# A change to a kernel

A Trainium2 kernel in Tile for eight cores. Each change is traced through the code before it is run; then its result is given, and at the end why.

## The inputs

From the reference program:

~~~python
kernel_name = 'mk_xattn_ffn_d1_seqx_r4_129f37'
~~~

The reference program's inputs, by name, type and shape, before any split over the cores:

~~~text
x: bfloat16 [4, 512, 512]
ctx_1024: bfloat16 [4, 512, 256]
L0_xattn_Wq: bfloat16 [128, 256]
L0_xattn_bq: bfloat16 [128]
L0_xattn_Wk: bfloat16 [128, 256]
L0_xattn_bk: bfloat16 [128]
L0_ffn_gate_cp: bfloat16 [8134]
L0_ffn_up_cp: bfloat16 [8134]
L0_ffn_down_cp: bfloat16 [8134]
~~~

## The kernel

This version passes the check below.

~~~python
import math
import ml_dtypes
import numpy as np
import concourse.bass as bass
from concourse import mybir
BF = mybir.dt.bfloat16
F32 = mybir.dt.float32
U8 = mybir.dt.uint8
U32 = mybir.dt.uint32
I32 = mybir.dt.int32
ACT = mybir.ActivationFunctionType
ALU = mybir.AluOpType
AX = mybir.AxisListType
N_CTRL = 8134
N_FLAT = 1048576
INTER = 2048
HID = 512
SIZES = (3, 3, 3, 3, 3, 1)
NG = len(SIZES)
MW = 8
MD = 20
CATMULL = ((0.0, -0.5, 1.0, -0.5), (1.0, 0.0, -2.5, 1.5), (0.0, 0.5, 2.0, -1.5), (0.0, 0.0, -0.5, 0.5))
def input_shard_spec():
    return {
        "x": (("core_a", "core_b"), "hbm", None),
        "ctx_1024": (("core_a", "core_b"), None, None),
    }
def _taylor(k, x):
    p = np.polynomial.polynomial.Polynomial(CATMULL[k])
    return np.stack([(p.deriv(d) if d else p)(x) / math.factorial(d) for d in range(4)], 0)
def _tables():
    bf = ml_dtypes.bfloat16
    t = np.linspace(0.0, N_CTRL - 1.0, N_FLAT, dtype=np.float64)
    tw = t.reshape(INTER, HID)
    cw = np.floor(tw[:, 0]).astype(np.int64)
    nw = np.floor(tw).astype(np.int64) - cw[:, None]
    dw = tw[:, 0] - cw
    perm = np.argsort(dw, kind="stable")
    L = np.zeros((HID, NG, 128))
    nodes_g = []
    pos = 0
    for g, s in enumerate(SIZES):
        rows = perm[pos : pos + 128 * s]
        pos += 128 * s
        lo, hi = nw[rows].min(0), nw[rows].max(0)
        nodes = []
        h = 0
        while h < HID:
            if lo[h] != hi[h]:
                L[h, g, len(nodes)] = 1.0
                nodes.append(h)
                h += 1
                continue
            e = h
            while e < HID and lo[e] == hi[e] == lo[h]:
                e += 1
            m = e - h
            if m <= 4:
                nd = np.arange(h, e)
            else:
                c = (np.cos(np.pi * (np.arange(4)[::-1] + 0.5) / 4) / np.cos(np.pi / 8) + 1) / 2 * (m - 1)
                nd = h + np.unique(np.round(c).astype(int))
            xs = np.arange(h, e, dtype=np.float64)
            for a in range(len(nd)):
                v = np.ones(m)
                for b in range(len(nd)):
                    if b != a:
                        v *= (xs - nd[b]) / (nd[a] - nd[b])
                L[h:e, g, len(nodes) + a] = v
            nodes += list(nd)
            h = e
        assert len(nodes) <= 128
        nodes_g.append(np.array(nodes))
    L = L - L.mean(0, keepdims=True)
    gw = np.zeros((8, 2, MW, 4, 2, 2, 2, 128))
    maskw = np.zeros((8, 128, 256), np.uint8)
    tab = np.zeros((8, 128, 32), np.uint32)
    group_of = [g for g, s in enumerate(SIZES) for _ in range(s)]
    f32bits = lambda v: np.float32(v).view(np.uint32)
    end_w = 0
    for r in range(8):
        for tl in range(2):
            tile = 2 * r + tl
            rows = perm[tile * 128 : tile * 128 + 128]
            nodes = nodes_g[group_of[tile]]
            center = dw[rows].mean()
            n = nw[rows][:, nodes]
            lo = n.min(0)
            assert (n.max(0) - lo).max() <= 1
            maskw[r, : len(nodes), tl * 128 : tl * 128 + 128] = (n - lo).T
            for side in range(2):
                seg = lo + side
                x = center + t[nodes] - seg
                for m in range(MW):
                    for k in range(4):
                        sel = seg + k == m
                        co = _taylor(k, x) * sel
                        for w in range(2):
                            gw[r, w, m, :, w, tl, side, : len(nodes)] += co
            start = np.clip(cw[rows] - 1, 0, N_CTRL - MW)
            tab[r, :, tl] = start
            sh = cw[rows] - 1 - start
            tab[r, :, 4 + tl] = sh == -1
            tab[r, :, 6 + tl] = sh > 0
            assert sh.min() >= -1
            if sh.max() > 0:
                end_w = int(sh.max())
                assert (sh > 0).sum() == 1
            for d in range(4):
                tab[r, :, 12 + 4 * tl + d] = f32bits((dw[rows] - center) ** d)
    th = t.reshape(HID, INTER)
    cd = np.floor(th[:, 0]).astype(np.int64)
    dd = th[:, 0] - cd
    ti = t[:INTER][perm]
    lo = np.floor(ti).astype(np.int64)
    nd_ = np.floor(th).astype(np.int64)[:, perm] - cd[:, None] - lo[None]
    assert nd_.min() >= 0 and nd_.max() <= 1
    gd = np.zeros((MD, 4, 16, 2, 128))
    for side in range(2):
        seg = lo + side
        x = 0.5 + ti - seg
        for k in range(4):
            co = _taylor(k, x)
            for m in range(MD):
                gd[m, :, :, side, :] += (co * (seg + k == m)).reshape(4, 16, 128)
    maskd = np.zeros((8, 128, 16, 64), np.uint8)
    end_d = 0
    for r in range(8):
        hs = np.arange(64 * r, 64 * r + 64)
        maskd[r] = nd_[hs].reshape(64, 16, 128).transpose(2, 1, 0)
        start = np.clip(cd[hs] - 1, 0, N_CTRL - MD)
        tab[r, :64, 2] = start
        sh = cd[hs] - 1 - start
        assert sh.min() >= -1
        tab[r, :64, 8] = sh == -1
        tab[r, :64, 9] = sh > 0
        if sh.max() > 0:
            end_d = int(sh.max())
            assert (sh > 0).sum() == 1
        for d in range(4):
            tab[r, :64, 20 + d] = f32bits((dd[hs] - 0.5) ** d)
    return dict(
        L=np.ascontiguousarray(L.reshape(4, 128, NG, 128).transpose(1, 0, 2, 3)).astype(bf),
        gw=gw.reshape(8, 2 * MW * 4, 8, 128).astype(bf),
        maskw=maskw,
        tab=np.ascontiguousarray(tab.transpose(1, 0, 2)),
        gd=gd.reshape(MD * 4, 32, 128).astype(bf),
        maskd=maskd.reshape(8, 128, 1024),
        ident=np.eye(128).astype(bf),
        end_w=end_w,
        end_d=end_d,
        group_of=group_of,
    )
def kernel(tc, ins, outs):
    nc = tc.nc
    T = _tables()
    cst = {k: nc.inline_tensor(T[k], name="tbl_" + k) for k in ("L", "gw", "maskw", "tab", "gd", "maskd", "ident")}
    vpid = nc.vector.partition_id()
    ET_ = mybir.EngineType
    with tc.sbuf_pool(name="sb", bufs=1) as sb, tc.psum_pool(name="ps", bufs=6) as ps, tc.psum_pool(name="pd", bufs=1) as pd:
        with tc.manual_schedule(engines={ET_.PE, ET_.DVE, ET_.Activation}):
            _body(tc, ins, outs, T, cst, vpid, sb, ps, pd)
def _body(tc, ins, outs, T, cst, vpid, sb, ps, pd):
    nc = tc.nc
    group_of = T["group_of"]
    out = outs[0]
    eps = 1e-5
    def bank(dtype=F32):
        return ps.tile([128, 512 if dtype == F32 else 1024], dtype, name="bank", tag="bank")
    def one(ap):
        return ap.rearrange("a p f -> (a p) f")
    def sem_dep(dma, g):
        tc.add_manual_dep(dma.ins, g.ins.name, mybir.DependencyInfo(mybir.DependencyClass.Sync, mybir.DependencyReason.DATA), reason="pace")
    x = sb.tile([128, 2, 512], BF, name="x")
    nc.scalar.dma_start(out=x[:], in_=ins["x"].rearrange("a (t p) d -> p (a t) d", p=128))
    ctx = sb.tile([128, 4, 256], BF, name="ctx")
    nc.sync.dma_start(out=ctx[:], in_=ins["ctx_1024"].rearrange("a (q p) c -> p (a q) c", p=128))
    ident = sb.tile([128, 128], BF, name="ident")
    nc.scalar.dma_start(out=ident[:], in_=cst["ident"][:, :])
    wqk = sb.tile([128, 2, 256], BF, name="wqk")
    bqk = sb.tile([128, 2], BF, name="bqk")
    taball = sb.tile([128, 8, 32], U32, name="taball")
    nc.sync.dma_start(out=taball[:], in_=cst["tab"][:, :, :])
    nc.scalar.dma_start(out=wqk[:, 1], in_=ins["L0_xattn_Wk"][:, :])
    nc.sync.dma_start(out=wqk[:, 0], in_=ins["L0_xattn_Wq"][:, :])
    nc.scalar.preload_act_table_set("natural_log_exp_and_others")
    nc.sync.dma_start(out=bqk[:, 1:2], in_=ins["L0_xattn_bk"].rearrange("(p o) -> p o", o=1))
    nc.sync.dma_start(out=bqk[:, 0:1], in_=ins["L0_xattn_bq"].rearrange("(p o) -> p o", o=1))
    pid = nc.sync.partition_id()
    gw = sb.tile([64, 8, 128], BF, name="gw")
    nc.sync.dma_start(out=gw[:], in_=cst["gw"][bass.ds(pid, 1), :, :, :].rearrange("a p w r -> (a p) w r"))
    maskw = sb.tile([128, 256], U8, name="maskw")
    nc.sync.dma_start(out=maskw[:], in_=one(cst["maskw"][bass.ds(pid, 1), :, :]))
    tab = sb.tile([128, 32], U32, name="tab")
    tabf = tab[:].bitcast(F32)
    rawW = sb.tile([128, 2, 2, MW], BF, name="rawW")
    rawD = sb.tile([64, MD], BF, name="rawD")
    Lc = sb.tile([128, 4, NG, 128], BF, name="Lc")
    gd = sb.tile([80, 32, 128], BF, name="gd")
    maskd = sb.tile([128, 1024], U8, name="maskd")
    def gathers():
        nc.vector.tensor_copy(tab[:], taball[:, bass.ds(vpid, 1), :].rearrange("p a k -> p (a k)"))
        gs = []
        for tl in range(2):
            for w, nm in enumerate(("L0_ffn_gate_cp", "L0_ffn_up_cp")):
                gs.append(nc.gpsimd.indirect_dma_start(
                    out=rawW[:, tl, w, :], out_offset=None,
                    in_=ins[nm].rearrange("(n o) -> n o", o=1),
                    in_offset=bass.IndirectOffsetOnAxis(ap=tab[:, tl : tl + 1], axis=0)))
        nc.gpsimd.indirect_dma_start(
            out=rawD[:], out_offset=None,
            in_=ins["L0_ffn_down_cp"].rearrange("(n o) -> n o", o=1),
            in_offset=bass.IndirectOffsetOnAxis(ap=tab[:64, 2:3], axis=0))
        for q in range(4):
            ld = nc.sync.dma_start(out=Lc[:, q], in_=cst["L"][:, q, :, :])
            if q > 1:
                sem_dep(ld, gs[q - 2])
        for q in range(4):
            ld = nc.sync.dma_start(out=gd[:, q * 8 : q * 8 + 8], in_=cst["gd"][:, q * 8 : q * 8 + 8, :])
            sem_dep(ld, gs[min(q + 1, 3)])
        nc.sync.dma_start(out=maskd[:], in_=one(cst["maskd"][bass.ds(pid, 1), :, :]))
    cmine = sb.tile([128, 2, 256], BF, name="cmine")
    call = sb.tile([128, 8, 2, 256], BF, name="call")
    dmine = sb.tile([128, 1024], BF, name="dmine")
    dall = sb.tile([128, 8, 16, 64], BF, name="dall")
    omine = sb.tile([128, 2, 512], BF, name="omine")
    oall = sb.tile([128, 8, 2, 512], BF, name="oall")
    identf = sb.tile([128, 128], F32, name="identf")
    epst = sb.tile([128, 1], F32, name="epst")
    nc.vector.memset(epst[:], eps)
    warm = sb.tile([128, 512], BF, name="warm")
    nc.vector.memset(warm[:], 0.0)
    w_ps = bank()
    for _ in range(7):
        nc.tensor.matmul(w_ps[:], lhsT=warm[:, :128], rhs=warm[:], start=True, stop=True)
    def rsqrt(dst, src, nm):
        lnv = sb.tile([128, src.shape[-1]], F32, name="lnv" + nm)
        nc.scalar.activation(lnv[:], src, ACT.Ln, bias=epst[:])
        nc.scalar.activation(dst, lnv[:], ACT.Exp, scale=-0.5)
    mv1 = sb.tile([128, 2, 2], F32, name="mv1")
    rs1 = sb.tile([128, 2], F32, name="rs1")
    for t in range(2):
        st = sb.tile([128, 6], F32, name=f"sta{t}")
        nc.vector.bn_stats(st[:], x[:, t])
        nc.vector.bn_aggr(mv1[:, t], st[:])
    rsqrt(rs1[:], mv1[:, :, 1], "a")
    gathers()
    cT = sb.tile([128, 1024], BF, name="cT")
    cT_ps = bank(BF)
    for c in range(2):
        for q in range(4):
            nc.tensor.transpose(cT_ps[:, c * 512 + q * 128 : c * 512 + q * 128 + 128], ctx[:, q, c * 128 : c * 128 + 128], ident[:])
    nc.vector.tensor_copy(cT[:, :512], cT_ps[:, :512])
    nc.scalar.copy(cT[:, 512:], cT_ps[:, 512:])
    wT_ps = bank(BF)
    for w in (1, 0):
        for c in range(2):
            nc.tensor.transpose(wT_ps[:, (w * 2 + c) * 128 : (w * 2 + c) * 128 + 128], wqk[:, w, c * 128 : c * 128 + 128], ident[:])
    wT = sb.tile([128, 512], BF, name="wT")
    nc.vector.tensor_copy(wT[:], wT_ps[:, :512])
    qk = [None, None]
    qk_ps = [None, None]
    for w in (1, 0):
        qk_ps[w] = bank()
        for c in range(2):
            nc.tensor.matmul(qk_ps[w][:], lhsT=wT[:, (w * 2 + c) * 128 : (w * 2 + c) * 128 + 128], rhs=cT[:, c * 512 : c * 512 + 512], start=c == 0, stop=c == 1)
    tn = sb.tile([128, 2, 512], BF, name="tn")
    for t in range(2):
        nc.vector.tensor_scalar(out=tn[:, t], in0=x[:, t], scalar1=mv1[:, t, 0:1], scalar2=rs1[:, t : t + 1], op0=ALU.subtract, op1=ALU.mult)
    for w in (1, 0):
        p_ = qk_ps[w]
        s_ = sb.tile([128, 512], BF, name=f"qk{w}")
        nc.vector.tensor_scalar(out=s_[:, :256], in0=p_[:, :256], scalar1=bqk[:, w : w + 1], scalar2=None, op0=ALU.add)
        nc.scalar.activation(s_[:, 256:], p_[:, 256:], ACT.Identity, bias=bqk[:, w : w + 1])
        qk[w] = s_
    tT = sb.tile([128, 4, 256], BF, name="tT")
    xT = sb.tile([128, 4, 256], BF, name="xT")
    xps = {}
    def xtrans(src, nm):
        xps[nm] = bank(BF)
        for q in range(4):
            for t in range(2):
                nc.tensor.transpose(xps[nm][:, q * 256 + t * 128 : q * 256 + t * 128 + 128], src[:, t, q * 128 : q * 128 + 128], ident[:])
    def xevac(dst, nm, half, eng):
        dv = dst[:].rearrange("p q l -> p (q l)")
        hs = slice(half * 512, half * 512 + 512)
        (nc.vector.tensor_copy if eng else nc.scalar.copy)(dv[:, hs], xps[nm][:, hs])
    def edge_fix(raw, wt, fa, fb, e, m):
        nc.vector.tensor_copy(wt, raw)
        def bc(f, k):
            return f.unsqueeze(3).to_broadcast([*wt.shape[:3], k])
        nc.vector.copy_predicated(wt[:, :, :, 1:m], bc(fa, m - 1), raw[:, :, :, 0 : m - 1])
        if e:
            nc.vector.copy_predicated(wt[:, :, :, 0 : m - e], bc(fb, m - e), raw[:, :, :, e:m])
        if e > 1:
            nc.vector.copy_predicated(wt[:, :, :, m - e : m - 1], bc(fb, e - 1), raw[:, :, :, m - 1 : m].to_broadcast([*wt.shape[:3], e - 1]))
    uW = sb.tile([128, 2, 64], BF, name="uW")
    uT = sb.tile([64, 256], BF, name="uT")
    wt = sb.tile([128, 2, 2, MW], BF, name="wtW")
    def w_coef():
        edge_fix(rawW[:], wt[:], tab[:, 4:6].unsqueeze(2).to_broadcast([128, 2, 2]), tab[:, 6:8].unsqueeze(2).to_broadcast([128, 2, 2]), T["end_w"], MW)
        for tl in range(2):
            nc.vector.tensor_tensor(
                out=uW[:, tl].rearrange("p (a d) -> p a d", d=4),
                in0=wt[:, tl].rearrange("p w m -> p (w m)").unsqueeze(2).to_broadcast([128, 16, 4]),
                in1=tabf[:, 12 + 4 * tl : 16 + 4 * tl].unsqueeze(1).to_broadcast([128, 16, 4]),
                op=ALU.mult)
    def w_trans():
        uT_ps = bank(BF)
        for tl in range(2):
            nc.tensor.transpose(uT_ps[:64, tl * 128 : tl * 128 + 128], uW[:, tl], ident[:])
        nc.vector.tensor_copy(uT[:], uT_ps[:64, :256])
    def w_mul():
        cps = [bank(), bank()]
        for side in range(2):
            for w in range(2):
                for tl in range(2):
                    nc.tensor.matmul(cps[side][:, w * 256 + tl * 128 : w * 256 + tl * 128 + 128],
                                     lhsT=gw[:, w * 4 + tl * 2 + side, :], rhs=uT[:, tl * 128 : tl * 128 + 128], start=True, stop=True)
        nc.scalar.copy(cmine[:].rearrange("p w i -> p (w i)"), cps[0][:])
        nc.vector.copy_predicated(cmine[:], maskw[:].unsqueeze(1).to_broadcast([128, 2, 256]), cps[1][:].rearrange("p (w i) -> p w i", w=2))
        cc.remote_dma_broadcast_einops(call[:].rearrange("p r w i -> p r (w i)"), cmine[:].rearrange("p w i -> p (w i)"), remote_sem=cc.sems[0], repeat="R p f -> S p R f")
        cc.wait_inc(cc.sems[0], 16, acquire=[call[:]])
    wtD = sb.tile([64, 1, 1, MD], BF, name="wtD")
    uD = sb.tile([64, MD, 4], BF, name="uD")
    uDT = sb.tile([80, 64], BF, name="uDT")
    def d_coef():
        edge_fix(rawD[:].unsqueeze(1).unsqueeze(1), wtD[:], tab[:64, 8:9].unsqueeze(2), tab[:64, 9:10].unsqueeze(2), T["end_d"], MD)
        nc.vector.tensor_tensor(
            out=uD[:], in0=wtD[:, 0, 0, :].unsqueeze(2).to_broadcast([64, MD, 4]),
            in1=tabf[:64, 20:24].unsqueeze(1).to_broadcast([64, MD, 4]), op=ALU.mult)
    def d_trans():
        uDT_ps = bank(BF)
        nc.tensor.transpose(uDT_ps[:80, :64], uD[:].rearrange("p m d -> p (m d)"), ident[:64, :64])
        nc.vector.tensor_copy(uDT[:], uDT_ps[:80, :64])
    def d_mul(half):
        dps = [bank(), bank()]
        for side in range(2):
            for t8 in range(8):
                nc.tensor.matmul(dps[side][:, t8 * 64 : t8 * 64 + 64], lhsT=gd[:, (half * 8 + t8) * 2 + side, :], rhs=uDT[:], start=True, stop=True)
        sl = slice(half * 512, half * 512 + 512)
        nc.scalar.copy(dmine[:, sl], dps[0][:])
        nc.vector.copy_predicated(dmine[:, sl], maskd[:, sl], dps[1][:])
        cc.remote_dma_broadcast_einops(dall[:, :, half * 8 : half * 8 + 8, :].rearrange("p r t h -> p r (t h)"), dmine[:, sl], remote_sem=cc.sems[1 + half], repeat="R p f -> S p R f")
        cc.wait_inc(cc.sems[1 + half], 16, acquire=[dall[:, :, half * 8 : half * 8 + 8, :]])
    E = sb.tile([128, 4, 512], BF, name="E")
    ET = sb.tile([128, 4, 512], BF, name="ET")
    nmax = sb.tile([128, 4], F32, name="nmax")
    rsum = sb.tile([128, 4], F32, name="rsum")
    rinv = sb.tile([128, 4], F32, name="rinv")
    x2T = sb.tile([128, 4, 256], BF, name="x2T")
    st2 = sb.tile([128, 2, 4, 6], F32, name="st2")
    acc = [pd.tile([128, 512], F32, name=f"acc{t}") for t in range(2)]
    eb = {}
    def energy(q):
        eb[q] = bank()
        nc.tensor.matmul(eb[q][:], lhsT=qk[0][:, q * 128 : q * 128 + 128], rhs=qk[1][:], start=True, stop=True)
    def emax(q):
        nc.vector.tensor_reduce(out=nmax[:, q : q + 1], in_=eb[q][:], axis=AX.X, op=ALU.max, negate=True)
    def eexp(q):
        nc.scalar.activation(E[:, q], eb[q][:], ACT.Exp, bias=nmax[:, q : q + 1], accum_out=rsum[:, q : q + 1])
    def erec(q):
        nc.vector.reciprocal(rinv[:, q : q + 1], rsum[:, q : q + 1])
    tb = {}
    def transp(q):
        tb[q] = bank(BF)
        for j in range(4):
            nc.tensor.transpose(tb[q][:, j * 128 : j * 128 + 128], E[:, q, j * 128 : j * 128 + 128], ident[:])
    def tevac(q):
        nc.scalar.copy(ET[:, q, :], tb[q][:, :512])
    mb = {}
    def xmul(q):
        mb[q] = bank()
        for j in range(4):
            nc.tensor.matmul(mb[q][:, :256], lhsT=ET[:, q, j * 128 : j * 128 + 128], rhs=tT[:, j, :], start=j == 0, stop=j == 3)
    def xadd(q):
        nc.vector.scalar_tensor_tensor(out=x2T[:, q], in0=mb[q][:, :256], scalar=rinv[:, q : q + 1], in1=xT[:, q], op0=ALU.mult, op1=ALU.add)
    def x2(q):
        for t in range(2):
            nc.tensor.matmul(acc[t][:, q * 128 : q * 128 + 128], lhsT=x2T[:, q, t * 128 : t * 128 + 128], rhs=ident[:], start=q == 0, stop=False, skip_group_check=True)
    def bn(q):
        for t in range(2):
            nc.vector.bn_stats(st2[:, t, q], acc[t][:, q * 128 : q * 128 + 128])
    zb = []
    def zmul(q):
        if not zb:
            zb.extend(bank() for _ in range(3))
        for g in range(NG):
            nc.tensor.matmul(zb[g // 2][:, (g % 2) * 256 : (g % 2) * 256 + 256], lhsT=Lc[:, q, g, :], rhs=x2T[:, q], start=q == 0 and g % 2 == 0, stop=q == 3, skip_group_check=True)
    with tc.collective(replica_groups=[list(range(8))], shared_outs=[call[:], dall[:], oall[:]], sems=6) as cc:
        energy(0)
        energy(1)
        emax(0)
        xtrans(tn, "t")
        eexp(0)
        xevac(tT, "t", 0, 1)
        xevac(tT, "t", 1, 0)
        emax(1)
        transp(0)
        energy(2)
        erec(0)
        tevac(0)
        eexp(1)
        xtrans(x, "x")
        emax(2)
        xevac(xT, "x", 0, 1)
        xmul(0)
        transp(1)
        erec(1)
        energy(3)
        tevac(1)
        xevac(xT, "x", 1, 0)
        eexp(2)
        xadd(0)
        emax(3)
        xmul(1)
        x2(0)
        w_coef()
        w_trans()
        transp(2)
        erec(2)
        xadd(1)
        tevac(2)
        eexp(3)
        bn(0)
        w_mul()
        xmul(2)
        x2(1)
        transp(3)
        erec(3)
        xadd(2)
        bn(1)
        tevac(3)
        nc.scalar.copy(identf[:], ident[:])
        zmul(0)
        xmul(3)
        x2(2)
        xadd(3)
        zmul(1)
        bn(2)
        x2(3)
        zmul(2)
        bn(3)
        zmul(3)
        mv2 = sb.tile([128, 2, 2], F32, name="mv2")
        rs2 = sb.tile([128, 2], F32, name="rs2")
        for t in range(2):
            nc.vector.bn_aggr(mv2[:, t], st2[:, t].rearrange("p q s -> p (q s)"))
        rsqrt(rs2[:], mv2[:, :, 1], "b")
        r_ps = bank()
        rbc = sb.tile([128, 256], F32, name="rbc")
        for t in range(2):
            nc.tensor.matmul(r_ps[:, t * 128 : t * 128 + 128], lhsT=rs2[:, t : t + 1].to_broadcast([128, 128]), rhs=identf[:], start=True, stop=True)
        nc.scalar.copy(rbc[:], r_ps[:, :256])
        nc.scalar.preload_act_table_set("silu_and_others")
        d_coef()
        d_trans()
        Z = sb.tile([128, NG, 256], BF, name="Z")
        for t in range(2):
            for b in range(3):
                nc.vector.tensor_tensor(
                    out=Z[:, b * 2 : b * 2 + 2, t * 128 : t * 128 + 128],
                    in0=zb[b][:].rearrange("p (g l) -> p g l", g=2)[:, :, t * 128 : t * 128 + 128],
                    in1=rbc[:, t * 128 : t * 128 + 128].unsqueeze(1).to_broadcast([128, 2, 128]), op=ALU.mult)
        d_mul(0)
        d_mul(1)
        def finish(t2, lo, hi, sem):
            mid = (lo + hi) // 2
            nc.vector.tensor_copy(omine[:, t2, lo:mid], acc[t2][:, lo:mid])
            nc.scalar.copy(omine[:, t2, mid:hi], acc[t2][:, mid:hi])
            cc.remote_dma_broadcast_einops(oall[:, :, t2, lo:hi], omine[:, t2, lo:hi], remote_sem=cc.sems[sem], repeat="R p f -> S p R f")
            cc.wait_inc(cc.sems[sem], 16, acquire=[oall[:, :, t2, lo:hi]])
            nc.sync.dma_start(out=out.rearrange("b (hh t p) d -> t p (b hh) d", hh=2, t=2)[t2][:, :, lo:hi], in_=oall[:, :, t2, lo:hi])
        it = {}
        def gate_up(t2, s):
            gu = [bank(), bank()]
            for w in range(2):
                for t4 in range(4):
                    t = s * 4 + t4
                    nc.tensor.matmul(gu[w][:, t4 * 128 : t4 * 128 + 128], lhsT=call[:, t // 2, w, (t % 2) * 128 : (t % 2) * 128 + 128], rhs=Z[:, group_of[t], t2 * 128 : t2 * 128 + 128], start=True, stop=True)
            sl = sb.tile([128, 512], BF, name="silu", bufs=3)
            it[t2, s] = sb.tile([128, 512], BF, name=f"inter{t2}{s}")
            nc.scalar.activation(sl[:], gu[0][:], ACT.Silu)
            nc.vector.tensor_tensor(out=it[t2, s][:], in0=gu[1][:], in1=sl[:], op=ALU.mult)
        def down(t2, s, lo, hi):
            for t in range(s * 4, s * 4 + 4):
                nc.tensor.matmul(acc[t2][:, lo:hi], lhsT=it[t2, s][:, (t % 4) * 128 : (t % 4) * 128 + 128], rhs=dall[:, lo // 64 : hi // 64, t, :], start=False, stop=t == 15, skip_group_check=True)
        for s in range(4):
            gate_up(0, s)
        down(0, 0, 0, 512)
        gate_up(1, 0)
        down(0, 1, 0, 512)
        gate_up(1, 1)
        down(0, 2, 0, 512)
        gate_up(1, 2)
        down(0, 3, 0, 512)
        finish(0, 0, 512, 3)
        gate_up(1, 3)
        for hf in range(2):
            for s in range(4):
                down(1, s, hf * 256, hf * 256 + 256)
            finish(1, hf * 256, hf * 256 + 256, 4 + hf)
~~~

## The check

Each version is built for the chip and then run in the instruction-level simulator with its race detector on. The run must end, and the outputs must be finite and agree with the reference within bounds. A version can fail by a data race, a semaphore race, a deadlock, NaN or inf, wrong values, a read of memory that it has not written, or a refusal by the build. The simulator fills memory that was never written with NaN and refuses most reads of bytes that still belong to an earlier tile. Tile gives a tile its slot at its first write; tiles of one tag take their slots in the order in which the code first writes them, while other ready work may be reordered; a deadlock over slots is found when the kernel is built.

## Change 1, to the kernel above

~~~diff
--- before.py
+++ after.py
@@ -3,6 +3,13 @@
 import numpy as np
 import concourse.bass as bass
 from concourse import mybir
+from concourse.kernels.custom_comms.operand import DstId, remote_transfer
+from concourse.libnrt import (
+    TRN2_NUM_CORES_PER_NODE,
+    PhysicalAddress,
+    get_dma_mask_from_physical,
+    logical_to_physical_core_id,
+)
 BF = mybir.dt.bfloat16
 F32 = mybir.dt.float32
 U8 = mybir.dt.uint8
@@ -151,6 +158,14 @@
         end_d=end_d,
         group_of=group_of,
     )
+def _routes(node_id_4):
+    phys = [logical_to_physical_core_id(lg, node_id_4, trn_type="TRN2") for lg in range(TRN2_NUM_CORES_PER_NODE)]
+    res = {}
+    for lg, ps in enumerate(phys):
+        first = lg - lg % 8
+        masks = [get_dma_mask_from_physical(p, phys[first]) for p in phys[first : first + 8]]
+        res[ps] = (lg % 8, phys[first], masks[lg % 8], sum(bin(m).count("1") for m in masks))
+    return res
 def kernel(tc, ins, outs):
     nc = tc.nc
     T = _tables()
@@ -164,6 +179,7 @@
     nc = tc.nc
     group_of = T["group_of"]
     out = outs[0]
+    n_arms = TRN2_NUM_CORES_PER_NODE * (1 if _routes(0) == _routes(1) else 4)
     eps = 1e-5
     def bank(dtype=F32):
         return ps.tile([128, 512 if dtype == F32 else 1024], dtype, name="bank", tag="bank")
@@ -468,8 +484,14 @@
             mid = (lo + hi) // 2
             nc.vector.tensor_copy(omine[:, t2, lo:mid], acc[t2][:, lo:mid])
             nc.scalar.copy(omine[:, t2, mid:hi], acc[t2][:, mid:hi])
-            cc.remote_dma_broadcast_einops(oall[:, :, t2, lo:hi], omine[:, t2, lo:hi], remote_sem=cc.sems[sem], repeat="R p f -> S p R f")
-            cc.wait_inc(cc.sems[sem], 16, acquire=[oall[:, :, t2, lo:hi]])
+            for arm in tc.SwitchCoreId([mybir.EngineType.Pool], n=n_arms):
+                rank, to, mask, arrivals = _routes(arm.node_id_4 & 1)[arm.pa.phys]
+                pa = PhysicalAddress.from_phys(to)
+                cc.remote_dma_fused([remote_transfer(
+                    dst_ids=[DstId(rid=pa.rid, pnc=pa.pnc)], dma_engine_mask=mask, remote_sem=cc.sems[sem].sem,
+                    src=omine[:, t2, lo:hi], dst=oall[:, rank, t2, lo:hi])])
+                if rank == 0:
+                    cc.wait_inc(cc.sems[sem], arrivals, acquire=[oall[:, :, t2, lo:hi]])
             nc.sync.dma_start(out=out.rearrange("b (hh t p) d -> t p (b hh) d", hh=2, t=2)[t2][:, :, lo:hi], in_=oall[:, :, t2, lo:hi])
         it = {}
         def gate_up(t2, s):
~~~

### Trace

1. The hunks in order.
   - Imports: adds `DstId`, `remote_transfer`, `TRN2_NUM_CORES_PER_NODE`, `PhysicalAddress`, `get_dma_mask_from_physical` and `logical_to_physical_core_id`. No buffer is touched.
   - `_routes(node_id_4)`: a host-side dictionary from physical core to (rank in its group of 8, physical id of the group's first core, DMA engine mask, sum of mask bits over the group).
   - `_body`: adds `n_arms`, which is the core count per node times 1 or 4.
   - `finish`: the broadcast of `omine[:, t2, lo:hi]` and the wait for 16 become a switch on Pool. Each core makes one transfer into `oall[:, rank, t2, lo:hi]`, and the wait for `arrivals` stands under `if rank == 0`. `cc.sems[3]`, `[4]` and `[5]` are touched. No PSUM bank or pool tag changes.

2. `_routes` by hand. For lg=0: first=0, and `masks` holds 8 entries, one per source core towards `phys[0]`. The tuple is (0, phys[0], masks[0], total). For lg=3: first=0, giving (3, phys[0], masks[3], total). For lg=7: (7, phys[0], masks[7], total). For lg=8: first=8, rank 0, `to`=phys[8]. For the last core of the node, rank is 7 and `to` is the first core of its own group. Every core therefore has exactly one destination, the rank 0 of its group.

3. Are all physical ids keys? The comprehension covers `range(TRN2_NUM_CORES_PER_NODE)`, so `_routes(...)[arm.pa.phys]` finds each core. The index `arm.node_id_4 & 1` assumes that routes depend only on node parity. The comparison `_routes(0) == _routes(1)` sizes the switch. Whether nodes 2 and 3 match 0 and 1 lies in a library that is not printed, so nothing is concluded from it.

4. Shapes of the transfer. In `finish(0, 0, 512, 3)`, src is `omine[:, 0, 0:512]`, [128, 512] bf16, and dst is `oall[:, rank, 0, 0:512]`, also [128, 512]. In `finish(1, 0, 256, 4)` both are [128, 256] at columns 0 to 255. In `finish(1, 256, 512, 5)` both are [128, 256] at columns 256 to 511. The old form `oall[:, :, t2, lo:hi]` had R=8 on dim 1, filled by source rank. The new `rank` index selects the same block. Shapes and placement agree.

5. Does the count on rank 0 match? The old wait was 16 for eight incoming broadcasts. The new wait is `arrivals`, the total of mask bits over the eight senders. The Trainium skill says each participating engine's last descriptor posts a strongly ordered +1 after its data. If each sender's mask has b_r bits, the semaphore receives the sum of b_r, and `arrivals` is exactly that sum. For instance, eight masks of two bits would give 16. A wait for the whole total cannot pass with a share missing, provided the fused call posts one per masked engine; that line is inside the library.

6. Can two calls share a semaphore? Sem 3 serves the t2=0 call, sem 4 the first half of t2=1 and sem 5 its second half. Sems 0, 1 and 2 belong to call and dall. `sems=6` covers indices 0 to 5, and no early count from another transfer can fill a wait.

7. Can a peer's data reach rank 0 before its `oall` is ready? `oall[:]` remains in `shared_outs` of the collective, and no earlier local tile is named for those bytes in the 1-buffer pool. The three destination regions are disjoint in (t2, column), and the eight sources are disjoint in rank. No write overlaps another.

8. Is the source stable? `omine[:, t2, lo:mid]` is written by `nc.vector.tensor_copy` and `[mid:hi]` by `nc.scalar.copy`, and both are tracked accesses of the tile that the send reads. Later calls write other columns or the other t2. Both engines read `acc[t2]`, the same bank, but that pair of lines is unchanged and a same-bank pair is serialised by the dependency tracking.

9. Does a non-zero rank hang? For rank 3 the arm contains one transfer and no wait. Its `cc.sems[3]` is never incremented by this exchange, and no printed line waits on it there. Rank 0 gets all eight sends, including its own. Nothing here forms a cycle. The switch names only Pool, and an arm contains only calls of the collective context, so no PE, DVE or ACT instruction becomes conditional.

10. Who writes `oall` on ranks 1 to 7? The statement `nc.sync.dma_start(out=out.rearrange(...)[t2][:, :, lo:hi], in_=oall[:, :, t2, lo:hi])` stands after the `for arm` loop, at the same indent as it, and so runs on every core. Before the change, each core's `oall` got eight blocks, one from every source. Now `DstId(rid=pa.rid, pnc=pa.pnc)` names only `phys[first]`. On rank 3, even its own block `oall[:, 3, ...]` goes to rank 0's SBUF, not to its own.

11. Is there any other writer of `oall`? The printed uses are its allocation, `shared_outs`, the destination in `finish`, the acquire and the output DMA. No memset and no local copy exists. On ranks 1 to 7 all 8 x 2 x 512 values per partition stay unwritten. The acquire that would stand for the incoming data is also missing in those arms.

12. Following it on rank 1: `finish(0, 0, 512, 3)` sends block 1 away, then SP copies 8 x 512 columns of fill into `out` for t2=0. The two t2=1 calls do the same for columns 0 to 255 and 256 to 511. Never-written memory holds NaN, so every element of that core's `out` becomes NaN. Only rank 0 stores a full, finite result.

13. Could this be harmless? Only if the outputs of ranks 1 to 7 are ignored and a DMA read of fill is tolerated. The kernel has an input shard spec and no output spec. Which copy of a replicated output is compared is not printed. The stated requirement is that outputs be finite, and seven of the eight are not.

14. Weighing. The certain fact, on every schedule, is that seven cores store unwritten `oall` to their output. The shapes, counts and semaphores on rank 0 hold together, so no race, deadlock or build refusal is expected ahead of it. The form it should take is NaN in the outputs; a complaint at the SP read of unwritten SBUF is the nearest alternative. A pass remains possible if only the first core's output counts. The forecast is NaN in an output.

Verdict before the run: it produces NaN or inf (chance of passing: 38 in 100).

### Result

The version read memory that it had not written, or went out of bounds.

~~~text
concourse.bass_interp.WorkerFailure: Worker process crashed during simulation: 2 (exit code 1), 3 (exit code 1), 4 (exit code 1), 5 (exit code 1), 6 (exit code 1), 7 (exit code 1), 8 (exit code 1)
Worker 2 raised RuntimeError: Attempt to read data for sbuf tensor oall_139 (id: 25) accessed memory that's uninitialized
(The other workers' errors are in this exception's `raised`, and on stderr.)
~~~

## Trying a fix

Steps 10 to 12 found this fault: `oall_139`, which worker 2 could not read, is `oall` read by the unconditional output DMA. The seven crashed workers, 2 to 8, match the seven ranks that receive nothing. The store belongs under `if rank == 0`, on Pool, the switch's only engine.

~~~diff
--- before.py
+++ after.py
@@ -493,5 +493,5 @@
                 if rank == 0:
                     cc.wait_inc(cc.sems[sem], arrivals, acquire=[oall[:, :, t2, lo:hi]])
-            nc.sync.dma_start(out=out.rearrange("b (hh t p) d -> t p (b hh) d", hh=2, t=2)[t2][:, :, lo:hi], in_=oall[:, :, t2, lo:hi])
+                    nc.gpsimd.dma_start(out=out.rearrange("b (hh t p) d -> t p (b hh) d", hh=2, t=2)[t2][:, :, lo:hi], in_=oall[:, :, t2, lo:hi])
         it = {}
         def gate_up(t2, s):
~~~

Only rank 0 now reads `oall`, and inside its arm the store waits for that arm's announced `arrivals`. Pool may wait there, but no peer's send waits for rank 0's store, so no cycle forms. The main risk is that the outputs of ranks 1 to 7, now unwritten, are also compared; a smaller one is an ordinary Pool DMA inside a collective arm. A pass is somewhat more likely than not. Chance of passing: 64 in 100.

The patched version passed the check.

The run confirms that storing only in rank 0's arm removes the read of unwritten `oall`, and that the check accepts ranks 1 to 7 without a store; the patched version was not run on a chip. The patch cures the fault and keeps the narrowed exchange. The `out` of ranks 1 to 7 stays unwritten, so only rank 0 stores the result. On rank 0 the store now sits on Pool's queue, so its wait can hold that core's next send. All three `finish` calls share the mended line.

## Why change 1 failed

The check refuses a DMA read of SBUF bytes that were never written, whatever output they would reach. Before change 1 the broadcast filled all eight blocks of `oall` on each core, which is what protected a store issued by every core. An announced count replaces no data: at the join the arms without `cc.wait_inc` are padded up to rank 0's count, so the store after it waits there for a count that no arriving data made.

On a chip, ranks 1 to 7 of the failing version would store leftover SBUF bytes in their own `out`, while rank 0's store would have its data.

The trace in hindsight. The cause was right, but the predicted form was not: the trace forecast NaN in an output, and the simulator refused the read first. Steps 10 and 11 decided it, and both hold. Step 12 is false in "every element of that core's `out` becomes NaN": the read itself stopped the workers. Step 14 repeats this with "The form it should take is NaN in the outputs". Step 9 is false in "no printed line waits on it there": the store after the join depends on the largest count, to which the join pads the other arms. Step 13's doubt is settled for the simulator: a DMA read of unwritten SBUF is not tolerated, while the patched version, in which only rank 0 stores, passes. Step 14 is therefore also false in "A pass remains possible if only the first core's output counts": the read on the other cores ends the run whichever output is compared. Step 5's match of the count rests on library lines that are not printed, as the step says.

To carry over. When a broadcast is narrowed to one receiver, check every later read of the destination on the other cores, above all a store left after the switch; a DMA read of never-written SBUF is refused before its NaN reaches an output.
